# A change to a kernel

A Trainium2 kernel in raw Bass. Each change is traced through the code before it is run; then its result is given, and at the end why.

## The inputs

From the reference program:

~~~python
kernel_name = 'mk_gnn_ffn_d1_gnn_r32_f297f7'
~~~

The reference program's inputs, by name, type and shape:

~~~text
x: float32 [625, 256]
src: int32 [20000]
dst: int32 [20000]
edge_attr_256: float32 [20000, 256]
L0_gnn_W1f: float32 [768, 256]
L0_gnn_b1f: float32 [256]
L0_gnn_W2f: float32 [256, 256]
L0_gnn_b2f: float32 [256]
L0_gnn_W1m: float32 [768, 256]
L0_gnn_b1m: float32 [256]
L0_gnn_W2m: float32 [256, 256]
L0_gnn_b2m: float32 [256]
L0_gnn_g_int: float32 [256]
L0_gnn_beta_int: float32 [256]
L0_gnn_g_bn: float32 [256]
L0_gnn_beta_bn: float32 [256]
L0_ffn_Wg: float32 [256, 8]
L0_ffn_bg: float32 [8]
L0_ffn_bias: float32 [8]
L0_ffn_W1: float32 [8, 256, 512]
L0_ffn_b1: float32 [8, 512]
L0_ffn_W2: float32 [8, 512, 256]
L0_ffn_b2: float32 [8, 256]
~~~

## The kernel

This version passes the check below. Parts that the changes do not touch are left out, as marked.

~~~python
from contextlib import ExitStack
import concourse.bass as bass
from concourse import mybir
F32 = mybir.dt.float32
F32R = mybir.dt.float32r
I32 = mybir.dt.int32
ALU = mybir.AluOpType
ACT = mybir.ActivationFunctionType
AX_X = mybir.AxisListType.X
P = 128
def gnn_moe(nc, x, src, dst, edge_attr, W1f, b1f, W2f, b2f, W1m, b1m, W2m, b2m,
            g_int, beta_int, g_bn, beta_bn, Wg, bg, bias, W1, b1, W2, b2, out):
    N, F = x.shape
    E = edge_attr.shape[0]
    NE, _, H = W1.shape
    TP = 125
    ROWS = ((0, TP // 16 * 16), (TP // 16 * 16, TP))
    NT = N // TP
    T = 4
    TE = P
    G = T * TE
    NF = E // G
    NG = NF + 1
    LAST = E - NF * G
    NQUAD = NG // 4
    KF = F // P
    KH = H // P
    F2 = 2 * F
    C = F2 // P
    EPS = 1e-5
    assert N == NT * TP and 0 < LAST <= 32 and NG % 4 == 0 and F == KF * P and F2 <= 512
    NPAD = N + N % 2
    HALF = [(0, 314), (314, NPAD)]
    PASSES = ((0, 0), (0, 1), (1, 0))
    table_dst = nc.dram_tensor("table_dst", (N, F2), F32, kind="Internal").ap()
    table_src = nc.dram_tensor("table_src", (N, F2), F32, kind="Internal").ap()
    z_gate = nc.dram_tensor("z_gate", (NG, P, KF, G), F32, kind="Internal").ap()
    h_val = nc.dram_tensor("h_val", (NG, P, KF, G), F32, kind="Internal").ap()
# ... lines 39 to 43 left out
    whole = ExitStack()
    with whole:
        def sb(stack, name, shape, dt=F32, side="left"):
            return stack.enter_context(nc.sbuf_tensor(name, shape, dt, side=side))
        def ps(stack, name, shape, dt=F32):
            return stack.enter_context(nc.psum_tensor(name, shape, dt))
        def sems(stack, *names):
            return [stack.enter_context(nc.semaphore(n)) for n in names]
# ... lines 52 to 57 left out
        gate_stats = sb(whole, "gate_stats", [P, KF, NG * 6])
        vecs = sb(whole, "vecs", [P, 6, KF])
        dst_stored, src_stored, v_in, vec_ok, w1_split, w2_split = sems(
            whole, "dst_stored", "src_stored", "v_in", "vec_ok", "w1_split", "w2_split")
        w2v_hl = [sb(whole, f"w2v_{n}", [P, KF, F], F32R) for n in ("hi", "lo")]
        ea_in = sems(whole, "ea_in0", "ea_in1")
        idx_in, idx_ok = sems(whole, "idx_in", "idx_ok")
        got_dst = sems(whole, *(f"got_dst{b}" for b in range(4)))
        got_src = sems(whole, *(f"got_src{b}" for b in range(4)))
        idx_num = sb(whole, "idx_num", [TE, NG, 2 * T])
        warm = sb(whole, "warm", [TP, 1])
        hv_hi, hv_lo = sems(whole, "hv_hi", "hv_lo")
        zg_stored = sems(whole, "zg_stored0", "zg_stored1")
        hv_stored = sems(whole, "hv_stored0", "hv_stored1")
        msg_mem = ExitStack()
        zg_st = [sb(msg_mem, f"zg_st{b}", [P, KF, G], side="right") for b in range(2)]
        hv_st = [sb(msg_mem, f"hv_st{b}", [P, KF, G], side="right") for b in range(2)]
        hvT_hl = [[sb(msg_mem, f"hvT{b}_{n}", [P, KF, G], F32R, side="right") for n in ("hi", "lo")]
# ... lines 76 to 87 left out
        def load_ea(sp, g, b, short=False):
            if short:
                sp.dma_start(ea[b][0:LAST, 0, :], edge_attr[NF * G:E]).then_inc(ea_in[b], 16)
            else:
                sp.dma_start(ea[b][:], ea_v[g]).then_inc(ea_in[b], 16)
# ... lines 93 to 97 left out
        with ExitStack() as s:
# ... lines 99 to 119 left out
            with nc.Block(no_gpsimd_drain=True) as block:
# ... lines 121 to 149 left out
                            sp.dma_start(table_src[t * TP + lo:t * TP + up, :],
                                         rows[1][lo:up, t, :]).then_inc(src_stored, 16)
                @block.gpsimd
                def _(pool):
                    nc.gpsimd.memset(row_int[:], -1).then_inc(ids_clear, 1)
                    nc.gpsimd.memset(warm[:], 1.0)
                    nc.gpsimd.memset(idx_num[:, NF, :], 0.0).then_inc(zeroed, 1)
                    nc.gpsimd.memset(ident[:], 0.0).then_inc(zeroed, 1)
                    pool.wait_ge(zeroed, 2)
                    nc.gpsimd.affine_select(out=ident[:], in_=ident[:], compare_op=ALU.not_equal, fill=1.0,
                                            base=0, pattern=[[-1, P]], channel_multiplier=1).then_inc(ident_ok, 1)
                    pool.wait_ge(idx_in, 96)
                    nc.gpsimd.tensor_copy(row_ids[:], row_int[:]).then_inc(ids_float, 1)
                    for n in range(2):
                        nc.gpsimd.tensor_copy(idx_num[0:LAST, NF, n * T:n * T + 1],
                                              last_int[:, n:n + 1]).then_inc(ids_float, 1)
                    pool.wait_ge(ids_spread, 1)
                    for b in range(4):
                        nc.gpsimd.tensor_copy(idx[b][:], idx_num[:, b, :]).then_inc(idx_ok, 1)
                    pool.wait_ge(idx_ok, 4)
                    gather_dst(pool, 0)
                @block.vector
                def _(dve):
# ... lines 173 to 175 left out
                    for t in range(NT):
                        dve.wait_ge(dve_done, t + 1)
                        nc.vector.bn_aggr(ln_mv[:, t, :], ln_stats[:, t, :]).then_inc(dve_done, 1)
                    dve.wait_ge(dve_done, 2 * NT)
                    nc.vector.tensor_scalar(ln_std[:], ln_mv[:, :, 1], EPS, None, ALU.add).then_inc(dve_done, 1)
                    dve.wait_ge(std_ok, 1)
                    nc.vector.reciprocal(ln_std[:], ln_std[:]).then_inc(dve_done, 1)
                    dve.wait_ge(dve_done, 2 * NT + 2)
                    def normalize(t):
                        nc.vector.tensor_scalar(xln[:, t, :], x_sb[:, t, :], ln_mv[:, t, 0:1], ln_std[:, t:t + 1],
                                                ALU.subtract, ALU.mult).then_inc(xln_ok, 1)
                    def x_lo(t):
                        dve.wait_ge(xT_hi, t + 1)
                        nc.vector.tensor_tensor(xT_hl[1][:, :, t * TP:(t + 1) * TP], p_xT[t % 4],
                                                xT_hl[0][:, :, t * TP:(t + 1) * TP], ALU.subtract).then_inc(xT_lo, 1)
                    def dst_weights_lo(k):
                        dve.wait_ge(wab_hi, 1)
                        nc.vector.tensor_tensor(w1ab_hl[1][:, 0, k], w1ab[:, 0, k], w1ab_hl[0][:, 0, k],
                                                ALU.subtract).then_inc(wab_lo0, 1)
                    def add_bias(t):
                        dve.wait_ge(row_psum, t + 1)
# ... lines 197 to 210 left out
                    nc.vector.tensor_tensor(w1ab_hl[1][:, 1], w1ab[:, 1], w1ab_hl[0][:, 1],
                                            ALU.subtract).then_inc(wab_lo, 1)
                    for t in range(2, NT):
                        add_bias(t)
                    dve.wait_ge(w1_split, 1)
                    nc.vector.tensor_tensor(w1_hl[1][:], w1raw[:], w1_hl[0][:], ALU.subtract).then_inc(w1_split, 1)
                    dve.wait_ge(w2_split, 1)
                    nc.vector.tensor_tensor(w2g_hl[1][:], w2raw[:, 0:KF], w2g_hl[0][:],
                                            ALU.subtract).then_inc(w2_split, 1)
                    nc.vector.tensor_tensor(w2v_hl[1][:], w2raw[:, KF:C], w2v_hl[0][:],
                                            ALU.subtract).then_inc(w2_split, 1)
                @block.scalar
                def _(act):
                    for a in range(2):
                        for b, w in enumerate((W1f, W1m)):
                            act.dma_start(w1ab[:, a, :, b * F:(b + 1) * F], w[a * F:(a + 1) * F, :].rearrange(
                                "(k p) n -> p k n", p=P)).then_inc(wab_in[a], 16)
                    for n, v in enumerate((g_int, beta_int, b2f, b2m, g_bn, beta_bn)):
                        act.dma_start(vec_rows[n * KF:(n + 1) * KF, :], v.rearrange("(k p) -> k p", p=P)).then_inc(
                            v_in, 16)
                    act.wait_ge(wab_in[0], 32)
                    nc.scalar.copy(w1ab_hl[0][:, 0], w1ab[:, 0]).then_inc(wab_hi, 1)
                    act.wait_ge(dve_done, 2 * NT + 1)
                    nc.scalar.activation(ln_std[:], ln_std[:], ACT.Sqrt).then_inc(std_ok, 1)
                    for t in range(NT):
                        act.wait_ge(xT_psum, t + 1)
                        nc.scalar.copy(xT_hl[0][:, :, t * TP:(t + 1) * TP], p_xT[t % 4]).then_inc(xT_hi, 1)
                    act.wait_ge(wab_in[1], 32)
                    nc.scalar.copy(w1ab_hl[0][:, 1], w1ab[:, 1]).then_inc(wab_hi, 1)
                    act.wait_ge(w_in2, 64)
                    nc.scalar.copy(w1_hl[0][:], w1raw[:]).then_inc(w1_split, 1)
                    nc.scalar.copy(w2g_hl[0][:], w2raw[:, 0:KF])
                    nc.scalar.copy(w2v_hl[0][:], w2raw[:, KF:C]).then_inc(w2_split, 1)
                    act.wait_ge(ident_ok, 1)
                    nc.scalar.activation(warm[:], warm[:], ACT.Silu)
                    act.wait_ge(ids_psum, 1)
                    nc.scalar.copy(idx_num[:, 0:NF, :].rearrange("p g c -> p c g"), p_ids).then_inc(ids_spread, 1)
                    nc.scalar.copy(vecs[:].rearrange("p n k -> p (n k)"), p_vec).then_inc(vec_ok, 1)
                    for t in range(NT):
                        act.wait_ge(row_psum, NT + t + 1)
                        nc.scalar.copy(rows[1][:, t, :], p_row[(NT + t) % 4]).then_inc(src_ok, 1)
                @block.tensor
                def _(pe):
# ... lines 254 to 288 left out
                    pe.wait_ge(v_in, 96)
                    nc.tensor.transpose(p_vec, vec_rows[:], ident[0:6 * KF, 0:6 * KF]).then_inc(ids_psum, 1)
                    pe.wait_ge(wab_lo, 1)
                    for t in range(NT):
# ... lines 293 to 301 left out
        def load_hidden(sp, g, b):
            sp.dma_start(hv[b][:], h_val[g]).then_inc(hv_in[b], 16)
        def hidden_hi(act, i, b):
            act.wait_ge(hv_in[b], 16 * i + 16)
            nc.scalar.copy(hvT_hl[b % 2][0][:], hv[b][:]).then_inc(hv_hi, 1)
        def split_hidden(pool, g, b):
            pool.wait_ge(hv_hi, g + 1)
            nc.gpsimd.tensor_tensor(hvT_hl[b % 2][1][:], hv[b][:], hvT_hl[b % 2][0][:],
                                    ALU.subtract).then_inc(hv_lo, 1)
        def groups(eng, step):
            for b in range(4):
                step(0, b, first=True)
            with eng.Fori(1, NQUAD - 1) as i:
                for b in range(4):
                    step(i, b)
            for b in range(4):
                step(NQUAD - 1, b, last=True)
        with ExitStack() as s:
            above = sb(s, "above", [NG, G])
            count = sb(s, "count", [NG, NT + 1])
            active_col = sb(s, "active_col", [NG, NT], I32)
            from_src = [sb(s, f"from_src{b}", [TE, T, F2]) for b in range(4)]
            eaT_hl = [[sb(s, f"eaT{b}_{n}", [P, KF, G], F32R) for n in ("hi", "lo")] for b in range(2)]
            p_eaT = [ps(s, f"p_eaT{b}", [P, 512]) for b in range(KF)]
            p_h1 = [ps(s, f"p_h1{c}", [P, 512]) for c in range(C)]
            p_z = [ps(s, f"p_z{b}", [P, 512]) for b in range(KF)]
            (counted, active_ok, eaT_psum, eaT_hi, eaT_lo, summed_ok, h1_psum, silu_ok, h_lo_ok,
             hv_ok, zg_psum, zg_copied, zg_stats, gather_free) = sems(
                s, "counted", "active_ok", "eaT_psum", "eaT_hi_s", "eaT_lo_s", "summed_ok", "h1_psum",
                "silu_ok", "h_lo_ok", "hv_ok", "zg_psum", "zg_copied", "zg_stats", "gather_free")
            with nc.Block(no_gpsimd_drain=True) as block:
                @block.sync
                def _(sp):
                    def store_gates(i, b, g):
                        sp.wait_ge(zg_copied, KF * g + KF)
                        sp.dma_start(z_gate[g], zg_st[b % 2][:]).then_inc(zg_stored[b % 2], 16)
                    def step(i, b, first=False, last=False):
                        g = 4 * i + b
                        if not (last and b >= 2):
                            sp.wait_ge(eaT_psum, KF * g + KF)
                            load_ea(sp, g + 2, b % 2, last and b == 1)
                        if not (first and b == 0):
                            store_gates(i, b + 1, g - 1)
                        sp.wait_ge(hv_ok, KF * g + KF)
                        sp.dma_start(h_val[g], hv_st[b % 2][:]).then_inc(hv_stored[b % 2], 16)
# ... lines 347 to 363 left out
                def _(pool):
                    def step(i, b, first=False, last=False):
                        g = 4 * i + b
                        if not (first and b == 0):
                            if not first:
                                pool.wait_ge(idx_ok, g + 1)
                                pool.sem_inc(gather_free, 1)
                                pool.wait_ge(h1_psum, C * (g - 3))
                            pool.sem_inc(gather_free, 1)
                            gather_dst(pool, b, last and b == 3)
                        pool.wait_ge(src_stored, 32 * NT)
                        for t, n in tiles(last and b == 3):
                            pool.indirect_dma_start(from_src[b][0:n, t, :], None, table_src, bass.IndirectOffsetOnAxis(
                                ap=idx[b][0:n, T + t:T + t + 1], axis=0)).then_inc(got_src[b], 16)
                    groups(pool, step)
                    for b in range(2):
                        split_hidden(pool, b, b)
                @block.scalar
                def _(act):
                    def ea_hi(g, par, w=G):
                        for k in range(KF):
                            act.wait_ge(eaT_psum, KF * g + k + 1)
                            nc.scalar.copy(eaT_hl[par][0][:, k, 0:w], p_eaT[k][:, 0:w]).then_inc(eaT_hi, 1)
                    def copy_gates(g, i, b, first=False, w=G):
                        for j in range(KF):
                            act.wait_ge(zg_psum, KF * g + j + 1)
                            if not first:
                                act.wait_ge(zg_stored[b % 2], 32 * i + 16 * (b // 2))
                                act.wait_ge(zg_stats, KF * g - KF)
                            nc.scalar.copy(zg_st[b % 2][:, j, 0:w], p_z[j][:, 0:w]).then_inc(zg_copied, 1)
                    def step(i, b, first=False, last=False):
                        g = 4 * i + b
                        w = LAST if last and b == 3 else G
                        if b > 0:
                            copy_gates(g - 1, i, b - 1, first and b < 3)
                        elif not first:
                            copy_gates(g - 1, i - 1, 3)
                        for k in range(KF):
                            act.wait_ge(h1_psum, C * g + k + 1)
                            if not (first and b == 0):
                                act.wait_ge(h_lo_ok, KF * g - KF + k + 1)
                            nc.scalar.activation(h_hl[0][:, k, 0:w], p_h1[k][:, 0:w], ACT.Silu)
                            nc.scalar.activation(h_full[k][:, 0:w], p_h1[k][:, 0:w], ACT.Silu).then_inc(silu_ok, 1)
                        if not (last and b == 3):
                            ea_hi(g + 1, (b + 1) % 2, LAST if last and b == 2 else G)
                        for k in range(KF):
                            act.wait_ge(h1_psum, C * g + KF + k + 1)
                            if not (first and b < 2):
                                act.wait_ge(hv_stored[b % 2], 32 * i + 16 * (b // 2))
                            nc.scalar.activation(hv_st[b % 2][:, k, 0:w], p_h1[KF + k][:, 0:w],
                                                 ACT.Silu).then_inc(hv_ok, 1)
                    ea_hi(0, 0)
                    groups(act, step)
                    for b in range(2):
                        hidden_hi(act, 0, b)
                    copy_gates(NG - 1, NQUAD - 1, 3, w=LAST)
                @block.vector
                def _(dve):
                    def ea_lo(g, par, w=G):
                        for k in range(KF):
                            dve.wait_ge(eaT_hi, KF * g + k + 1)
                            nc.vector.tensor_tensor(eaT_hl[par][1][:, k, 0:w], p_eaT[k][:, 0:w],
                                                    eaT_hl[par][0][:, k, 0:w], ALU.subtract).then_inc(eaT_lo, 1)
                    def gate_statistics(g, par, w=G):
                        for j in range(KF):
                            dve.wait_ge(zg_copied, KF * g + j + 1)
                            nc.vector.bn_stats(gate_stats[:, j, bass.ds(g * 6, 6)],
                                               zg_st[par][:, j, 0:w]).then_inc(zg_stats, 1)
                    def compare(n):
                        if n:
# ... lines 434 to 439 left out
                    def sum_rows(i, b, short=False):
                        rows = tiles(short)
                        dve.wait_ge(got_dst[b], 16 * T * i + 16 * len(rows))
                        dve.wait_ge(got_src[b], 16 * T * i + 16 * len(rows))
                        for t, n in rows:
                            nc.vector.tensor_tensor(pre[b][0:n, t, :], pre[b][0:n, t, :], from_src[b][0:n, t, :],
                                                    ALU.add).then_inc(summed_ok, 1)
                    def step(i, b, first=False, last=False):
                        g = 4 * i + b
                        w = LAST if last and b == 3 else G
                        if not last:
                            nc.vector.tensor_copy(idx[b][:], idx_num[:, bass.ds(g + 4, 1), :].rearrange(
                                "p a c -> p (a c)")).then_inc(idx_ok, 1)
                        if not (first and b == 0):
                            gate_statistics(g - 1, (b + 1) % 2)
                        for k in range(KF):
                            dve.wait_ge(silu_ok, KF * g + k + 1)
                            nc.vector.tensor_tensor(h_hl[1][:, k, 0:w], h_full[k][:, 0:w], h_hl[0][:, k, 0:w],
                                                    ALU.subtract).then_inc(h_lo_ok, 1)
                            if first and b > 0:
                                compare(2 * b - 2 + k)
                                count_above(2 * b - 2 + k)
                        if not (last and b == 3):
                            ea_lo(g + 1, (b + 1) % 2, LAST if last and b == 2 else G)
                            sum_rows(i + (b == 3), (b + 1) % 4, last and b == 2)
                        if first and b == 3:
                            dve.wait_ge(counted, 2 * NT + 2)
                            nc.vector.tensor_tensor(active_col[:], count[:, 0:NT], count[:, 1:NT + 1],
                                                    ALU.subtract).then_inc(active_ok, 1)
                    ea_lo(0, 0)
                    sum_rows(0, 0)
                    groups(dve, step)
                    gate_statistics(NG - 1, 1, LAST)
                @block.tensor
                def _(pe):
                    def transpose_ea(g, i, b, short=False):
                        pe.wait_ge(ea_in[b % 2], 32 * i + 16 * (b // 2) + 16)
                        for k in range(KF):
                            for t, n in tiles(short):
                                last = nc.tensor.transpose(p_eaT[k][:, t * TE:t * TE + n],
# ... lines 480 to 493 left out
                    def add_rows(g, b, c, short):
# ... lines 495 to 501 left out
                        last.then_inc(h1_psum, 1)
                    def second_layer(g, w, first=False):
                        pe.wait_ge(h_lo_ok, KF * g + KF)
                        for j in range(KF):
                            if not first:
                                pe.wait_ge(zg_copied, KF * g - KF + j + 1)
                            n = 0
                            for k in range(KF):
                                for wp, dp in PASSES:
                                    last = nc.tensor.matmul(p_z[j][:, 0:w], w2g_hl[wp][:, k, j * P:(j + 1) * P],
                                                            h_hl[dp][:, k, 0:w], start=n == 0, stop=n == 5)
                                    n += 1
                            last.then_inc(zg_psum, 1)
                    def step(i, b, first=False, last=False):
                        g = 4 * i + b
                        short = last and b == 3
                        w = LAST if short else G
                        pe.wait_ge(eaT_lo, KF * g + KF)
                        if first and b == 0:
                            for c in range(C):
                                first_layer(g, b, c, True, w)
                            transpose_ea(1, 0, 1)
                            for c in range(C):
                                add_rows(g, b, c, False)
                            second_layer(g, w, True)
                            return
                        for c in range(C):
                            if c == KF and not short:
                                transpose_ea(g + 1, i + (b == 3), (b + 1) % 4, last and b == 2)
                            first_layer(g, b, c, False, w)
                            add_rows(g, b, c, short)
                        second_layer(g, w)
                    transpose_ea(0, 0, 0)
                    pe.wait_ge(w1_split, 2)
                    pe.wait_ge(w2_split, 3)
                    groups(pe, step)
        edge_mem.close()
        agg = sb(whole, "agg", [TP, NT, F])
        raw1 = [sb(whole, f"raw1_{b}", [P, KF, H]) for b in range(2)]
        raw2 = [sb(whole, f"raw2_{b}", [P, KH, F]) for b in range(2)]
        w1e = [[sb(whole, f"w1e{b}_{n}", [P, KF, H], F32R) for n in ("hi", "lo")] for b in range(2)]
        w2e = [[sb(whole, f"w2e{b}_{n}", [P, KH, F], F32R) for n in ("hi", "lo")] for b in range(2)]
        gate_b = sb(whole, "gate_b", [TP, 2, NE])
# ... lines 545 to 548 left out
        raw_in = sems(whole, "raw_in0", "raw_in1")
        w1e_hi, w1e_lo, w2e_hi, w2e_lo = sems(whole, "w1e_hi", "w1e_lo", "w2e_hi", "w2e_lo")
        def load_expert(sp, e, b):
            sp.dma_start(raw1[b][:], W1[e].rearrange("(k p) n -> p k n", p=P)).then_inc(raw_in[b], 16)
            sp.dma_start(raw2[b][:], W2[e].rearrange("(k p) n -> p k n", p=P)).then_inc(raw_in[b], 16)
        with ExitStack() as s:
            mv = sb(s, "mv", [P, KF, 2])
            tmp = sb(s, "tmp", [P, 4, KF])
            msgT = sb(s, "msgT", [P, KF, G])
            msg = sb(s, "msg", [TE, 2, T, F], F32R)
            onehot = [sb(s, f"onehot{b}", [TE, T, N], F32R) for b in range(2)]
            node_id = sb(s, "node_id", [TE, N])
            zeros = sb(s, "zeros", [TP, F2])
            zeros_r = sb(s, "zeros_r", [TP, F2], F32R)
            p_msg = [ps(s, f"p_msg{j}", [P, T, P]) for j in range(KF)]
            p_v = [ps(s, f"p_v{j}", [P, 512]) for j in range(KF)]
            p_agg = [ps(s, f"p_agg{n}", [TP, 2, F]) for n in range((NT + 1) // 2)]
            (chain, std2_ok, bn_ok, zero_ok, gate_ok, v_psum, msgT_ok, msg_psum,
             msg_hi, msg_lo, onehot_free, summed, agg_ok) = sems(
                s, "chain", "std2_ok", "bn_ok", "zero_ok", "gate_ok", "v_psum", "msgT_ok",
                "msg_psum", "msg_hi", "msg_lo", "onehot_free", "summed", "agg_ok")
            with nc.Block(no_gpsimd_drain=True) as block:
                @block.sync
                def _(sp):
                    for b in range(2):
                        sp.wait_ge(hv_stored[b], 16 * (NG // 2))
                        sp.wait_ge(zg_stored[b], 16 * (NG // 2))
                    with sp.Fori(1, NQUAD) as i:
                        for b in range(4):
                            g = 4 * i + b
                            sp.wait_ge(hv_lo, g - 3)
                            load_hidden(sp, g, b)
                            sp.wait_ge(msgT_ok, KF * (g - 3))
                            load_gates(sp, g, b)
                    for b in range(2):
                        load_expert(sp, b, b)
                    for n, v in enumerate((bg, bias)):
                        sp.dma_start(gate_b[:, n, :], spread(v, NE)).then_inc(n_in, 16)
                    sp.dma_start(wg_sb[:], Wg.rearrange("(k p) e -> p k e", p=P)).then_inc(n_in, 16)
                    sp.dma_start(b1_sb[:], b1.rearrange("e (m p) -> (e m) p", p=P)).then_inc(n_in, 16)
                    sp.dma_start(b2_sb[:], b2).then_inc(n_in, 16)
                @block.gpsimd
                def _(pool):
                    nc.gpsimd.iota(node_id[:], pattern=[[1, N]], base=0, channel_multiplier=0,
                                   allow_small_or_imprecise_dtypes=True).then_inc(ids_ok, 1)
                    def step(i, b, first=False, last=False):
                        if not (last and b >= 2):
                            split_hidden(pool, 4 * i + b + 2, (b + 2) % 4)
                        if last and b >= 2:
                            e = b - 2
                            pool.wait_ge(w1e_hi, e + 1)
                            nc.gpsimd.tensor_tensor(w1e[e][1][:], raw1[e][:], w1e[e][0][:],
                                                    ALU.subtract).then_inc(w1e_lo, 1)
                            pool.wait_ge(w2e_hi, e + 1)
                            nc.gpsimd.tensor_tensor(w2e[e][1][:], raw2[e][:], w2e[e][0][:],
                                                    ALU.subtract).then_inc(w2e_lo, 1)
                    groups(pool, step)
                @block.scalar
                def _(act):
                    def sigmoid(i, b):
                        act.wait_ge(gate_in[b], 16 * i + 16)
                        for j in range(KF):
                            nc.scalar.activation(gate[b][:, j, :], gate[b][:, j, :], ACT.Sigmoid,
                                                 bias=tmp[:, 3, j:j + 1],
                                                 scale=tmp[:, 1, j:j + 1]).then_inc(gate_ok, 1)
                    def step(i, b, first=False, last=False):
                        g = 4 * i + b
                        if not (last and b >= 2):
                            act.wait_ge(v_psum, KF * (g + 1))
                            hidden_hi(act, i + (b >= 2), (b + 2) % 4)
                        rows, nt = (LAST, 1) if last and b == 3 else (TE, T)
                        for j in range(KF):
                            act.wait_ge(msg_psum, KF * g + j + 1)
                            nc.scalar.copy(msg[0:rows, 0, 0:nt, j * P:(j + 1) * P],
                                           p_msg[j][0:rows, 0:nt]).then_inc(msg_hi, 1)
                        if not (last and b == 3):
                            sigmoid(i + (b == 3), (b + 1) % 4)
                        if last:
                            act.wait_ge(raw_in[b // 2], 32)
                            if b % 2 == 0:
                                nc.scalar.copy(w1e[b // 2][0][:], raw1[b // 2][:]).then_inc(w1e_hi, 1)
                            else:
                                nc.scalar.copy(w2e[b // 2][0][:], raw2[b // 2][:]).then_inc(w2e_hi, 1)
                    nc.scalar.activation(warm[:], warm[:], ACT.Sqrt)
                    act.wait_ge(chain, 2)
                    nc.scalar.activation(tmp[:, 0, :], tmp[:, 0, :], ACT.Sqrt).then_inc(std2_ok, 1)
                    act.wait_ge(bn_ok, 1)
                    sigmoid(0, 0)
                    groups(act, step)
                    act.wait_ge(summed, 1)
                    nc.scalar.copy(agg[:, 0:2, :], p_agg[0][:]).then_inc(agg_ok, 1)
                @block.vector
                def _(dve):
                    dve.wait_ge(vec_ok, 1)
                    for j in range(KF):
                        last = nc.vector.bn_aggr(mv[:, j, :], gate_stats[:, j, :])
                    last.then_inc(chain, 1)
                    dve.wait_ge(chain, 1)
                    nc.vector.tensor_scalar(tmp[:, 0, :], mv[:, :, 1], EPS, None, ALU.add).then_inc(chain, 1)
                    nc.vector.tensor_tensor(tmp[:, 2, :], mv[:, :, 0], vecs[:, 2, :], ALU.add).then_inc(chain, 1)
                    dve.wait_ge(chain, 3)
                    nc.vector.tensor_tensor(tmp[:, 2, :], vecs[:, 2, :], tmp[:, 2, :],
                                            ALU.subtract).then_inc(chain, 1)
                    dve.wait_ge(std2_ok, 1)
                    nc.vector.reciprocal(tmp[:, 1, :], tmp[:, 0, :]).then_inc(chain, 1)
                    dve.wait_ge(chain, 5)
                    nc.vector.tensor_tensor(tmp[:, 1, :], tmp[:, 1, :], vecs[:, 0, :], ALU.mult).then_inc(chain, 1)
                    dve.wait_ge(chain, 6)
                    nc.vector.tensor_tensor(tmp[:, 3, :], tmp[:, 2, :], tmp[:, 1, :], ALU.mult).then_inc(chain, 1)
                    dve.wait_ge(chain, 7)
                    nc.vector.tensor_tensor(tmp[:, 3, :], tmp[:, 3, :], vecs[:, 1, :], ALU.add).then_inc(bn_ok, 1)
                    nc.vector.memset(zeros[:], 0.0).then_inc(zero_ok, 1)
                    dve.wait_ge(zero_ok, 1)
                    nc.vector.tensor_copy(zeros_r[:], zeros[:]).then_inc(zero_ok, 1)
                    flags = [dve.alloc_register(f"dve_active{n}") for n in range(NT)]
                    def message(j, g, b, w=G):
                        dve.wait_ge(v_psum, KF * g + j + 1)
                        dve.wait_ge(gate_ok, KF * g + j + 1)
                        nc.vector.scalar_tensor_tensor(out=msgT[:, j, 0:w], in0=p_v[j][:, 0:w],
                                                       scalar=vecs[:, 3, j:j + 1], in1=gate[b][:, j, 0:w],
                                                       op0=ALU.add, op1=ALU.mult).then_inc(msgT_ok, 1)
                    def one_hot(g, par, rows=TE, nt=T):
                        for n in range(NT):
                            with dve.If_ne(flags[n], 0):
# ... lines 673 to 678 left out
                    def step(i, b, first=False, last=False):
                        g = 4 * i + b
                        rows, nt = (LAST, 1) if last and b == 3 else (TE, T)
                        for j in range(KF):
                            dve.wait_ge(msg_hi, KF * g + j + 1)
                            nc.vector.tensor_tensor(msg[0:rows, 1, 0:nt, j * P:(j + 1) * P], p_msg[j][0:rows, 0:nt],
                                                    msg[0:rows, 0, 0:nt, j * P:(j + 1) * P],
                                                    ALU.subtract).then_inc(msg_lo, 1)
                        if not (last and b == 3):
                            dve.load(flags, active[:, bass.ds((g + 1) * NT, NT)])
                            for j in range(KF):
                                message(j, g + 1, (b + 1) % 4, LAST if last and b == 2 else G)
                            if last and b == 2:
                                one_hot(g + 1, (b + 1) % 2, LAST, 1)
                            else:
                                one_hot(g + 1, (b + 1) % 2)
# ... lines 695 to 701 left out
                    dve.wait_ge(summed, 1)
                    nc.vector.tensor_copy(agg[:, 2:4, :], p_agg[1][:]).then_inc(agg_ok, 1)
                    nc.vector.tensor_copy(agg[:, 4, :], p_agg[2][:, 0, :]).then_inc(agg_ok, 1)
                @block.tensor
                def _(pe):
                    flags = [pe.alloc_register(f"pe_active{n}") for n in range(NT)]
                    def second_layer(g, par, w=G):
                        pe.wait_ge(hv_lo, g + 1)
                        for j in range(KF):
                            n = 0
                            for k in range(KF):
                                for wp, dp in PASSES:
                                    last = nc.tensor.matmul(p_v[j][:, 0:w], w2v_hl[wp][:, k, j * P:(j + 1) * P],
                                                            hvT_hl[par][dp][:, k, 0:w], start=n == 0, stop=n == 5)
                                    n += 1
                            last.then_inc(v_psum, 1)
                    def step(i, b, first=False, last=False):
                        g = 4 * i + b
                        for j in range(KF):
                            pe.wait_ge(msgT_ok, KF * g + j + 1)
                            for t, n in tiles(last and b == 3):
                                done = nc.tensor.transpose(p_msg[j][0:n, t, :], msgT[:, j, t * TE:t * TE + n],
                                                           ident[:])
                            done.then_inc(msg_psum, 1)
                        if not (last and b == 3):
                            second_layer(g + 1, (b + 1) % 2, LAST if last and b == 2 else G)
                        pe.load(flags, active[:, bass.ds(g * NT, NT)])
                        for n in range(NT):
                            with pe.If_ne(flags[n], 0):
                                pe.wait_ge(msg_lo, KF * g + KF)
                                for t, rows in tiles(last and b == 3):
                                    for part in range(2):
                                        nc.tensor.matmul(p_agg[n // 2][:, n % 2, :],
                                                         onehot[b % 2][0:rows, t, n * TP:(n + 1) * TP],
                                                         msg[0:rows, part, t, :], start=False, stop=False)
                    second_layer(0, 0)
                    pe.wait_ge(zero_ok, 2)
                    for bank in p_agg:
                        nc.tensor.matmul(bank[:], zeros_r[:, 0:TP], zeros_r[:], start=True, stop=False)
                    pe.wait_ge(active_in, 16)
                    groups(pe, step)
                    for bank in p_agg:
                        last = nc.tensor.matmul(bank[:], zeros_r[:, 0:TP], zeros_r[:], start=False, stop=True)
                    last.then_inc(summed, 1)
        msg_mem.close()
        with ExitStack() as s:
            NH = 2 * KH
            ND = 3
            acc = sb(s, "acc", [TP, NT, F])
            weight = sb(s, "weight", [TP, NT, NE])
            xnT = sb(s, "xnT", [P, KF, NPAD])
# ... lines 753 to 797 left out
            with nc.Block(no_gpsimd_drain=True) as block:
                @block.sync
                def _(sp):
                    with sp.Fori(1, NE // 2) as i:
                        for b in range(2):
                            e = 2 * i + b
                            sp.wait_ge(w1e_lo, e - 1)
                            sp.dma_start(raw1[b][:], W1[e].rearrange("(k p) n -> p k n", p=P)).then_inc(
                                raw_in[b], 16)
                            sp.wait_ge(w2e_lo, e - 1)
                            sp.dma_start(raw2[b][:], W2[e].rearrange("(k p) n -> p k n", p=P)).then_inc(
                                raw_in[b], 16)
                    for t in range(NT):
                        sp.wait_ge(y_added, NT * NE - NT + t + 1)
                        for lo, up in ROWS:
                            sp.dma_start(out_v[lo:up, t, :], acc[lo:up, t, :]).then_inc(out_in, 16)
                    sp.wait_ge(out_in, 32 * NT)
                @block.gpsimd
                def _(pool):
                    nc.gpsimd.iota(expert_id[:], pattern=[[0, NT], [1, NE]], base=0, channel_multiplier=0,
                                   allow_small_or_imprecise_dtypes=True).then_inc(ids2_ok, 1)
                    pool.wait_ge(xnT_lo, NT)
                    for t in range(NT):
                        cols = slice(t * TP, (t + 1) * TP)
                        nc.gpsimd.tensor_tensor(xnT[:, :, cols], xnT_hl[0][:, :, cols], xnT_hl[1][:, :, cols],
                                                ALU.add).then_inc(xnT_ok, 1)
                @block.scalar
                def _(act):
                    nc.scalar.activation(warm[:], warm[:], ACT.Sqrt)
                    act.wait_ge(var_ok, 1)
                    nc.scalar.activation(bn_col[:, 1, :], bn_col[:, 0, :], ACT.Sqrt).then_inc(std3_ok, 1)
                    act.wait_ge(b1_psum, 1)
                    nc.scalar.copy(b1T[:], p_b1T).then_inc(b1T_ok, 1)
                    act.wait_ge(pad_ok, 2)
                    nc.scalar.copy(xnT_hl[0][:, :, N:NPAD], xnT[:, :, N:NPAD]).then_inc(pad_ok, 1)
                    for n, (lo, up) in enumerate(((0, ND), (ND, NT))):
                        act.wait_ge(eps_ok, n + 1)
                        nc.scalar.activation(ln_std[:, lo:up], ln_std[:, lo:up], ACT.Sqrt).then_inc(std4_ok, 1)
                        for t in range(lo, up):
                            act.wait_ge(xnT_psum, t + 1)
# ... lines 838 to 883 left out
                def _(dve):
# ... lines 885 to 898 left out
                    for k in range(KF):
                        dve.wait_ge(bn_done, KF + k + 1)
                        nc.vector.bn_aggr(bn_mv[:, k, :], bn_st[:, k, :]).then_inc(bn_done, 1)
                    dve.wait_ge(bn_done, 3 * KF)
                    nc.vector.tensor_scalar(bn_col[:, 0, :], bn_mv[:, :, 1], EPS, None, ALU.add).then_inc(var_ok, 1)
                    dve.wait_ge(std3_ok, 1)
                    then(nc.vector.reciprocal(bn_col[:, 2, :], bn_col[:, 1, :]))
                    nc.vector.tensor_tensor(bn_col[:, 2, :], bn_col[:, 2, :], vecs[:, 4, :],
                                            ALU.mult).then_inc(scale_ok, 1)
                    dve.wait_ge(scale_ok, 1)
                    then(nc.vector.tensor_tensor(bn_col[:, 3, :], bn_mv[:, :, 0], bn_col[:, 2, :], ALU.mult))
                    nc.vector.tensor_tensor(bn_col[:, 4, :], vecs[:, 5, :], bn_col[:, 3, :],
                                            ALU.subtract).then_inc(shift_ok, 1)
                    def ln_statistics(lo, up):
                        for t in range(lo, up):
# ... lines 914 to 1143 left out
_INS = ["x", "src", "dst", "edge_attr_256", "L0_gnn_W1f", "L0_gnn_b1f", "L0_gnn_W2f", "L0_gnn_b2f", "L0_gnn_W1m",
# ... lines 1145 to 1147 left out
def kernel(**inputs):
# ... lines 1149 to 1154 left out
    for name in _INS:
        a = _np.ascontiguousarray(inputs[name])
        arrays[f"in_{name}_dram"] = a
        args.append(nc.dram_tensor(f"in_{name}_dram", a.shape, _mybir.dt.from_np(a.dtype), kind="ExternalInput").ap())
    out = nc.dram_tensor("out_0_dram", inputs["x"].shape, _mybir.dt.float32, kind="ExternalOutput").ap()
# ... lines 1160 to 1163 left out
~~~

## The check

Each version is built for the chip and then run in the instruction-level simulator with its race detector on. The run must end, and the outputs must be finite and agree with the reference within bounds. A version can fail by a data race, a semaphore race, a deadlock, NaN or inf, wrong values, a read of memory that it has not written, or a refusal by the build. The simulator fills memory that was never written with NaN and refuses most reads of bytes that still belong to an earlier tile. The race detector takes semaphore waits and drains, with what follows from them, as order. Queue order serves between TensorE's matmuls and transposes, except in the row-tile case below; on another engine it does not order a compute instruction's write after an earlier compute instruction's read, whatever the distance. It also counts as data races, when nothing orders them, two engines on one PSUM bank and 32-partition quadrant, reads included; two matmuls from different row tiles of one tiling mode into one bank and quadrant; and two Pool instructions in which different Q7 cores both read or both write the same 16 partitions, the cores being counted from each operand's start partition. A wait on an engine's compute instruction covers its earlier compute instructions. Most reads of SBUF or PSUM bytes last written under another tensor's name are refused, padding included.

## Change 1, to the kernel above

~~~diff
--- before.py
+++ after.py
@@ -316,6 +316,22 @@
                     step(i, b)
             for b in range(4):
                 step(NQUAD - 1, b, last=True)
+        mv = sb(whole, "mv", [P, KF, 2])
+        tmp = sb(whole, "tmp", [P, 4, KF])
+        part_mv = sb(whole, "part_mv", [P, KF, 2, 2])
+        chain, std2_ok, bn_ok, v_psum, part_ok = sems(whole, "chain", "std2_ok", "bn_ok", "v_psum", "part_ok")
+        zv_mem = ExitStack()
+        p_z = p_v = [ps(zv_mem, f"p_zv{b}", [P, 512]) for b in range(KF)]
+        def value_layer(pe, g, par, w=G):
+            pe.wait_ge(hv_lo, g + 1)
+            for j in range(KF):
+                n = 0
+                for k in range(KF):
+                    for wp, dp in PASSES:
+                        last = nc.tensor.matmul(p_v[j][:, 0:w], w2v_hl[wp][:, k, j * P:(j + 1) * P],
+                                                hvT_hl[par][dp][:, k, 0:w], start=n == 0, stop=n == 5)
+                        n += 1
+                last.then_inc(v_psum, 1)
         with ExitStack() as s:
             above = sb(s, "above", [NG, G])
             count = sb(s, "count", [NG, NT + 1])
@@ -324,7 +340,6 @@
             eaT_hl = [[sb(s, f"eaT{b}_{n}", [P, KF, G], F32R) for n in ("hi", "lo")] for b in range(2)]
             p_eaT = [ps(s, f"p_eaT{b}", [P, 512]) for b in range(KF)]
             p_h1 = [ps(s, f"p_h1{c}", [P, 512]) for c in range(C)]
-            p_z = [ps(s, f"p_z{b}", [P, 512]) for b in range(KF)]
             (counted, active_ok, eaT_psum, eaT_hi, eaT_lo, summed_ok, h1_psum, silu_ok, h_lo_ok,
              hv_ok, zg_psum, zg_copied, zg_stats, gather_free) = sems(
                 s, "counted", "active_ok", "eaT_psum", "eaT_hi_s", "eaT_lo_s", "summed_ok", "h1_psum",
@@ -406,6 +421,9 @@
                             nc.scalar.activation(h_full[k][:, 0:w], p_h1[k][:, 0:w], ACT.Silu).then_inc(silu_ok, 1)
                         if not (last and b == 3):
                             ea_hi(g + 1, (b + 1) % 2, LAST if last and b == 2 else G)
+                        if last and b == 2:
+                            for n in range(2):
+                                hidden_hi(act, 0, n)
                         for k in range(KF):
                             act.wait_ge(h1_psum, C * g + KF + k + 1)
                             if not (first and b < 2):
@@ -414,9 +432,11 @@
                                                  ACT.Silu).then_inc(hv_ok, 1)
                     ea_hi(0, 0)
                     groups(act, step)
-                    for b in range(2):
-                        hidden_hi(act, 0, b)
                     copy_gates(NG - 1, NQUAD - 1, 3, w=LAST)
+                    nc.scalar.activation(warm[:], warm[:], ACT.Sqrt)
+                    act.wait_ge(chain, 2)
+                    nc.scalar.activation(tmp[:, 0, :], tmp[:, 0, :], ACT.Sqrt).then_inc(std2_ok, 1)
+                    nc.scalar.activation(warm[:], warm[:], ACT.Sigmoid)
                 @block.vector
                 def _(dve):
                     def ea_lo(g, par, w=G):
@@ -462,14 +482,49 @@
                         if not (last and b == 3):
                             ea_lo(g + 1, (b + 1) % 2, LAST if last and b == 2 else G)
                             sum_rows(i + (b == 3), (b + 1) % 4, last and b == 2)
+                        if last and b == 2:
+                            join_statistics()
                         if first and b == 3:
                             dve.wait_ge(counted, 2 * NT + 2)
                             nc.vector.tensor_tensor(active_col[:], count[:, 0:NT], count[:, 1:NT + 1],
                                                     ALU.subtract).then_inc(active_ok, 1)
+                    def join_statistics():
+                        half = (NF - 1) // 2
+                        dve.wait_ge(zg_stats, KF * (NF - 1))
+                        for j in range(KF):
+                            for h in range(2):
+                                nc.vector.bn_aggr(part_mv[:, j, h, :], gate_stats[
+                                    :, j, h * half * 6:(h + 1) * half * 6]).then_inc(part_ok, 1)
+                        joined = gate_stats[:, :, (NF - 2) * 6:(NF - 1) * 6].rearrange("p k (h c) -> p k h c", c=3)
+                        dve.wait_ge(part_ok, 2 * KF)
+                        nc.vector.memset(joined[:, :, :, 0], float(half * G)).then_inc(part_ok, 1)
+                        nc.vector.tensor_copy(joined[:, :, :, 1], part_mv[:, :, :, 0]).then_inc(part_ok, 1)
+                        nc.vector.tensor_scalar(joined[:, :, :, 2], part_mv[:, :, :, 1], float(half * G), None,
+                                                ALU.mult).then_inc(part_ok, 1)
                     ea_lo(0, 0)
                     sum_rows(0, 0)
                     groups(dve, step)
                     gate_statistics(NG - 1, 1, LAST)
+                    dve.wait_ge(vec_ok, 1)
+                    dve.wait_ge(zg_stats, KF * NG)
+                    dve.wait_ge(part_ok, 2 * KF + 3)
+                    for j in range(KF):
+                        last = nc.vector.bn_aggr(mv[:, j, :], gate_stats[:, j, (NF - 2) * 6:NG * 6])
+                    last.then_inc(chain, 1)
+                    dve.wait_ge(chain, 1)
+                    nc.vector.tensor_scalar(tmp[:, 0, :], mv[:, :, 1], EPS, None, ALU.add).then_inc(chain, 1)
+                    nc.vector.tensor_tensor(tmp[:, 2, :], mv[:, :, 0], vecs[:, 2, :], ALU.add).then_inc(chain, 1)
+                    dve.wait_ge(chain, 3)
+                    nc.vector.tensor_tensor(tmp[:, 2, :], vecs[:, 2, :], tmp[:, 2, :],
+                                            ALU.subtract).then_inc(chain, 1)
+                    dve.wait_ge(std2_ok, 1)
+                    nc.vector.reciprocal(tmp[:, 1, :], tmp[:, 0, :]).then_inc(chain, 1)
+                    dve.wait_ge(chain, 5)
+                    nc.vector.tensor_tensor(tmp[:, 1, :], tmp[:, 1, :], vecs[:, 0, :], ALU.mult).then_inc(chain, 1)
+                    dve.wait_ge(chain, 6)
+                    nc.vector.tensor_tensor(tmp[:, 3, :], tmp[:, 2, :], tmp[:, 1, :], ALU.mult).then_inc(chain, 1)
+                    dve.wait_ge(chain, 7)
+                    nc.vector.tensor_tensor(tmp[:, 3, :], tmp[:, 3, :], vecs[:, 1, :], ALU.add).then_inc(bn_ok, 1)
                 @block.tensor
                 def _(pe):
                     def transpose_ea(g, i, b, short=False):
@@ -535,6 +590,8 @@
                     pe.wait_ge(w1_split, 2)
                     pe.wait_ge(w2_split, 3)
                     groups(pe, step)
+                    pe.wait_ge(zg_copied, KF * NG)
+                    value_layer(pe, 0, 0)
         edge_mem.close()
         agg = sb(whole, "agg", [TP, NT, F])
         raw1 = [sb(whole, f"raw1_{b}", [P, KF, H]) for b in range(2)]
@@ -552,8 +609,6 @@
             sp.dma_start(raw1[b][:], W1[e].rearrange("(k p) n -> p k n", p=P)).then_inc(raw_in[b], 16)
             sp.dma_start(raw2[b][:], W2[e].rearrange("(k p) n -> p k n", p=P)).then_inc(raw_in[b], 16)
         with ExitStack() as s:
-            mv = sb(s, "mv", [P, KF, 2])
-            tmp = sb(s, "tmp", [P, 4, KF])
             msgT = sb(s, "msgT", [P, KF, G])
             msg = sb(s, "msg", [TE, 2, T, F], F32R)
             onehot = [sb(s, f"onehot{b}", [TE, T, N], F32R) for b in range(2)]
@@ -561,11 +616,10 @@
             zeros = sb(s, "zeros", [TP, F2])
             zeros_r = sb(s, "zeros_r", [TP, F2], F32R)
             p_msg = [ps(s, f"p_msg{j}", [P, T, P]) for j in range(KF)]
-            p_v = [ps(s, f"p_v{j}", [P, 512]) for j in range(KF)]
             p_agg = [ps(s, f"p_agg{n}", [TP, 2, F]) for n in range((NT + 1) // 2)]
-            (chain, std2_ok, bn_ok, zero_ok, gate_ok, v_psum, msgT_ok, msg_psum,
+            (zero_ok, gate_ok, msgT_ok, msg_psum,
              msg_hi, msg_lo, onehot_free, summed, agg_ok) = sems(
-                s, "chain", "std2_ok", "bn_ok", "zero_ok", "gate_ok", "v_psum", "msgT_ok",
+                s, "zero_ok", "gate_ok", "msgT_ok",
                 "msg_psum", "msg_hi", "msg_lo", "onehot_free", "summed", "agg_ok")
             with nc.Block(no_gpsimd_drain=True) as block:
                 @block.sync
@@ -629,9 +683,6 @@
                                 nc.scalar.copy(w1e[b // 2][0][:], raw1[b // 2][:]).then_inc(w1e_hi, 1)
                             else:
                                 nc.scalar.copy(w2e[b // 2][0][:], raw2[b // 2][:]).then_inc(w2e_hi, 1)
-                    nc.scalar.activation(warm[:], warm[:], ACT.Sqrt)
-                    act.wait_ge(chain, 2)
-                    nc.scalar.activation(tmp[:, 0, :], tmp[:, 0, :], ACT.Sqrt).then_inc(std2_ok, 1)
                     act.wait_ge(bn_ok, 1)
                     sigmoid(0, 0)
                     groups(act, step)
@@ -639,24 +690,6 @@
                     nc.scalar.copy(agg[:, 0:2, :], p_agg[0][:]).then_inc(agg_ok, 1)
                 @block.vector
                 def _(dve):
-                    dve.wait_ge(vec_ok, 1)
-                    for j in range(KF):
-                        last = nc.vector.bn_aggr(mv[:, j, :], gate_stats[:, j, :])
-                    last.then_inc(chain, 1)
-                    dve.wait_ge(chain, 1)
-                    nc.vector.tensor_scalar(tmp[:, 0, :], mv[:, :, 1], EPS, None, ALU.add).then_inc(chain, 1)
-                    nc.vector.tensor_tensor(tmp[:, 2, :], mv[:, :, 0], vecs[:, 2, :], ALU.add).then_inc(chain, 1)
-                    dve.wait_ge(chain, 3)
-                    nc.vector.tensor_tensor(tmp[:, 2, :], vecs[:, 2, :], tmp[:, 2, :],
-                                            ALU.subtract).then_inc(chain, 1)
-                    dve.wait_ge(std2_ok, 1)
-                    nc.vector.reciprocal(tmp[:, 1, :], tmp[:, 0, :]).then_inc(chain, 1)
-                    dve.wait_ge(chain, 5)
-                    nc.vector.tensor_tensor(tmp[:, 1, :], tmp[:, 1, :], vecs[:, 0, :], ALU.mult).then_inc(chain, 1)
-                    dve.wait_ge(chain, 6)
-                    nc.vector.tensor_tensor(tmp[:, 3, :], tmp[:, 2, :], tmp[:, 1, :], ALU.mult).then_inc(chain, 1)
-                    dve.wait_ge(chain, 7)
-                    nc.vector.tensor_tensor(tmp[:, 3, :], tmp[:, 3, :], vecs[:, 1, :], ALU.add).then_inc(bn_ok, 1)
                     nc.vector.memset(zeros[:], 0.0).then_inc(zero_ok, 1)
                     dve.wait_ge(zero_ok, 1)
                     nc.vector.tensor_copy(zeros_r[:], zeros[:]).then_inc(zero_ok, 1)
@@ -705,16 +738,6 @@
                 @block.tensor
                 def _(pe):
                     flags = [pe.alloc_register(f"pe_active{n}") for n in range(NT)]
-                    def second_layer(g, par, w=G):
-                        pe.wait_ge(hv_lo, g + 1)
-                        for j in range(KF):
-                            n = 0
-                            for k in range(KF):
-                                for wp, dp in PASSES:
-                                    last = nc.tensor.matmul(p_v[j][:, 0:w], w2v_hl[wp][:, k, j * P:(j + 1) * P],
-                                                            hvT_hl[par][dp][:, k, 0:w], start=n == 0, stop=n == 5)
-                                    n += 1
-                            last.then_inc(v_psum, 1)
                     def step(i, b, first=False, last=False):
                         g = 4 * i + b
                         for j in range(KF):
@@ -724,7 +747,7 @@
                                                            ident[:])
                             done.then_inc(msg_psum, 1)
                         if not (last and b == 3):
-                            second_layer(g + 1, (b + 1) % 2, LAST if last and b == 2 else G)
+                            value_layer(pe, g + 1, (b + 1) % 2, LAST if last and b == 2 else G)
                         pe.load(flags, active[:, bass.ds(g * NT, NT)])
                         for n in range(NT):
                             with pe.If_ne(flags[n], 0):
@@ -734,7 +757,6 @@
                                         nc.tensor.matmul(p_agg[n // 2][:, n % 2, :],
                                                          onehot[b % 2][0:rows, t, n * TP:(n + 1) * TP],
                                                          msg[0:rows, part, t, :], start=False, stop=False)
-                    second_layer(0, 0)
                     pe.wait_ge(zero_ok, 2)
                     for bank in p_agg:
                         nc.tensor.matmul(bank[:], zeros_r[:, 0:TP], zeros_r[:], start=True, stop=False)
@@ -743,6 +765,7 @@
                     for bank in p_agg:
                         last = nc.tensor.matmul(bank[:], zeros_r[:, 0:TP], zeros_r[:], start=False, stop=True)
                     last.then_inc(summed, 1)
+        zv_mem.close()
         msg_mem.close()
         with ExitStack() as s:
             NH = 2 * KH
~~~

### Trace

1. Hunks in order.
 - After `groups`: `mv`, `tmp`, `part_mv` in SBUF under `whole`; semaphores `chain`, `std2_ok`, `bn_ok`, `v_psum`, `part_ok`; `p_z = p_v` is one list of KF PSUM tiles `p_zv`; `value_layer` replaces `second_layer` of the message phase.
 - The edge phase loses its own `p_z`.
 - ACT `step`: `hidden_hi(act, 0, n)` moves into the last quad at b == 2. The ACT tail gains a Sqrt on `warm`, a wait on `chain`, a Sqrt on `tmp[:, 0, :]`, and a Sigmoid on `warm`.
 - DVE: `join_statistics` at last b == 2, then the scale/shift chain moved into this phase.
 - PE: wait on `zg_copied`, then `value_layer(pe, 0, 0)`.
 - Message phase: the old copies of all this are removed, and `zv_mem.close()` is added.

2. PSUM space. `F2 <= 512` gives KF at most 2 and C at most 4. Edge phase: 2 `p_zv` + 2 `p_eaT` + 4 `p_h1` = 8 banks. Message phase: 2 `p_zv` + 2 `p_msg` + 3 `p_agg` (NT 5, as the copies of `p_agg[2]` show) = 7. `zv_mem` closes after the message stack, so nothing remains for the expert phase.

3. Shared banks: can `value_layer(pe, 0, 0)` overwrite gates still being read? The only readers of `p_z` are the ACT copies in `copy_gates`, each incrementing `zg_copied`, KF per group over NG groups. `pe.wait_ge(zg_copied, KF * NG)` needs all of them. `bn_stats` reads `zg_st`, not PSUM. Each j starts with `start=n == 0`, so the old written-bits do not leak. The weights `w2v_hl` are covered by `w2_split` 3: ACT's one, DVE's two. Closed.

4. Operands of `value_layer`. `hvT_hl[0][0]` comes from ACT and `[0][1]` from Pool; `hv_lo` 1 follows `hv_hi` 1. Nothing in the printed edge phase used `hvT_hl` before, so the earlier copy meets no reader. The message phase then continues at g + 1, and `v_psum` counts KF per group as before.

5. Could the moved `hidden_hi` deadlock? It waits `hv_in[b]` 16 before ACT makes `hv_ok` for g = NG - 2. SP waits for that `hv_ok` in its step. Whether SP issues the loads of hidden groups 0 and 1 before that wait is in the left-out lines after SP's `sp.dma_start(h_val[g] ...)`. No finding can rest there.

6. `join_statistics` numbers. NG is a multiple of 4, so NF is 3 mod 4 and NF - 1 is even; take NG = 8, NF = 7, half = 3. At last b == 2, g = 6, and `gate_statistics(5)` was issued in this step, so `zg_stats` reaches KF*6 = KF*(NF - 1). The two `bn_aggr` halves cover slots 0..2 and 3..5. Slot 5 = NF - 2 is then overwritten by two records (count 3*512, mean, variance times count). The final `bn_aggr` reads slots 5, 6, 7. Every group is counted once, and the short group keeps its own count.

7. Ordering inside it. The overwrites of slot 5 follow `dve.wait_ge(part_ok, 2 * KF)`, so both the `bn_aggr` reads and the writes of `part_mv` are complete. The three overwrites touch separate columns 0, 1 and 2. The final read waits `part_ok` 2*KF + 3 and `zg_stats` KF*NG. The total of `part_ok` is exactly 2*KF + 3. All operands are fp32 in SBUF with matching [P, KF, 2] shapes.

8. The `chain` sequence. Increments are: `bn_aggr` 1, two DVE ops to 3, subtract 4, reciprocal 5, two multiplies to 7. The waits at 1, 3, 5, 6, 7 precede their readers. ACT waits 2, writes `tmp[:, 0, :]`, and increments `std2_ok`, which DVE awaits before reciprocal. ACT's `copy_gates(NG - 1 ...)` precedes its wait on `chain`, so DVE's last statistics can finish and no cycle appears. `bn_ok` is reached in this phase and read in the next.

9. The ACT tail and its neighbours. The added lines are:
 `nc.scalar.activation(warm[:], warm[:], ACT.Sqrt)`
 `act.wait_ge(chain, 2)`
 `nc.scalar.activation(tmp[:, 0, :], tmp[:, 0, :], ACT.Sqrt).then_inc(std2_ok, 1)`
 `nc.scalar.activation(warm[:], warm[:], ACT.Sigmoid)`
 The first and the fourth both read and write the same bytes of `warm`, in one block. Does anything order them? The Sqrt on `warm` increments no semaphore. The wait on `chain` is met by DVE instructions, which depend on `zg_copied` from ACT copies issued before the Sqrt on `warm`; they say nothing of that Sqrt's completion.

10. Could `std2_ok` supply the order? A wait on it would cover the earlier Sqrt on `warm`, but only DVE waits on it, and ACT waits on nothing between the Sqrt on `tmp` and the Sigmoid. No drain stands between them. The Trainium skill's VectorE page says that same-engine succession does not make a read after a write safe, and it reports the same stale read for a ScalarE accumulator output used by the next operation. By the check, ACT queue order does not order the Sigmoid's write after the Sqrt's read, at any distance.

11. Was this pattern already present? In the old code as printed, the Silu on `warm`, the Sqrt of the message phase and the Sqrt of the expert phase each stood in a separate `nc.Block`, one access per block. The change puts two in one block, so the end of a block no longer separates them. This pair is new, and the fact that `warm` holds only a dummy value does not alter the overlap of its bytes.

12. Semaphores and SBUF. Five semaphores now live in `whole`, only `part_ok` being new. SBUF growth is a few dozen bytes per partition. Which side `edge_mem` uses is in left-out lines, so the stacking of `mv` and `tmp` against its close is not judged.

13. Weighing. The arithmetic of the joined statistics, the reuse of `p_zv`, and the moved chain all close. The `warm` pair is unordered on every schedule and is met at the end of the edge phase. The possible load cycle in step 5 depends on unseen lines and ranks below. The forecast is a data race on `warm` between ACT's Sqrt and its Sigmoid.

Verdict before the run: it fails with a data race (chance of passing: 10 in 100).

### Result

The version failed with a data race.

~~~text
RaceCondition: Single-core race (core 0)
READ(warm) without proper synchronization with prior op WRITE(warm) which is Activation instruction #432, but this READ is only synchronized with Activation instructions through #431.
Prior Instruction I-1294 : ACT Activation out=[dt.float32@warm_set:[[1, 125], [1, 1]]] in=[dt.float32@warm_set:[[1, 125], [1, 1]], 0, 1, 0] func=ActivationFunctionType.Sqrt 
Current Instruction I-1297 : ACT Activation out=[dt.float32@warm_set:[[1, 125], [1, 1]]] in=[dt.float32@warm_set:[[1, 125], [1, 1]], 0, 1, 0] func=ActivationFunctionType.Sigmoid 
~~~

## Trying a fix

Steps 9 to 11 found this fault. I-1294, Activation #432, is the Sqrt on `warm`; I-1297 is the Sigmoid, synchronized only through #431. The Sigmoid needs a wait covering #432; `std2_ok` at 1, raised by the later Sqrt on `tmp`, supplies it without another semaphore.

~~~diff
--- before.py
+++ after.py
@@ -437,4 +437,5 @@
                     act.wait_ge(chain, 2)
                     nc.scalar.activation(tmp[:, 0, :], tmp[:, 0, :], ACT.Sqrt).then_inc(std2_ok, 1)
+                    act.wait_ge(std2_ok, 1)
                     nc.scalar.activation(warm[:], warm[:], ACT.Sigmoid)
                 @block.vector
~~~

The wait covers the Sqrt on `tmp` and every earlier ACT instruction, so both the read and the write of `warm` are ordered before the Sigmoid. `std2_ok` has one increment in all, already issued when ACT waits, so no cycle and no extra count arise. The remaining risk is a fault in the message phase that the race hid; the reuse of `p_zv` and the joined statistics look closed, which leaves that risk small. Chance of passing: 87 in 100.

The patched version passed the check.

The run confirms that an ACT wait on `std2_ok` orders the Sqrt on `warm` before the Sigmoid, and the check found no second fault behind the race; the patched version was not run on a chip. The patch cures the fault and keeps the whole change. It also orders the Sigmoid after the Sqrt on `tmp`. A `then_inc` on the Sqrt on `warm`, awaited before the Sigmoid, would order less.

## Why change 1 failed

The deciding rule, that ACT's queue order is no order for a read after a write, comes from the message and the stated check. In the kernel before the change each printed activation on `warm` stood in its own `nc.Block`, and the one in the message phase was also covered by ACT's later `act.wait_ge(bn_ok, 1)`, since `bn_ok` follows DVE's wait on `std2_ok`.

On a chip a read after a write on one engine can be stale; the VectorE page of the Trainium skill measured this, with one intervening op removing it on DVE, and here the Sqrt on `tmp` intervenes. No printed line uses `warm` as data; it is only overwritten in place. Harm to the output is therefore unlikely; not run on a chip.

The trace in hindsight. The forecast was right, and steps 9 and 10 decided it. Step 10 names the Sigmoid's write after the Sqrt's read, while the message names the Sigmoid's read after the Sqrt's write; step 9 had both accesses. Step 11's "one access per block" holds for ACT's printed lines only: Pool's `nc.gpsimd.memset(warm[:], 1.0)` shares the first block with the Silu, and ACT's wait on `ident_ok` orders it before the Silu.

The load cycle of step 5 rested on left-out lines. The patched version has the same `hidden_hi` placement, and its pass settles that the simulator meets no deadlock there. The same pass settles the `edge_mem` doubt of step 12.

To carry over. When two instructions on one engine other than TensorE touch the same bytes and one writes what the other reads, check whether a wait or a drain between them covers the first, even on a scratch tile; a wait on another engine's semaphore covers the first only if that engine's own waits had covered it.
